# A change to a kernel

A Trainium2 kernel in Tile for eight cores. Each change is traced through the code before it is run; then its result is given, and at the end why.

## The inputs

From the reference program:

~~~python
kernel_name = 'mk_seq_preln_d2_jaxref_r8_8dbafa'
~~~

The reference program's inputs, by name, type and shape, before any split over the cores:

~~~text
L0_attn_hidden_states: bfloat16 [16, 512, 128]
L0_attn_w_attn: bfloat16 [384, 128]
L0_attn_b_attn: bfloat16 [384]
L0_attn_w_proj: bfloat16 [128, 128]
L0_attn_b_proj: bfloat16 [128]
L0_ffn_Wg: bfloat16 [128, 8]
L0_ffn_bg: bfloat16 [8]
L0_ffn_W1: bfloat16 [8, 128, 512]
L0_ffn_b1: bfloat16 [8, 512]
L0_ffn_W2: bfloat16 [8, 512, 128]
L0_ffn_b2: bfloat16 [8, 128]
L1_attn_w_Q: bfloat16 [128, 128]
L1_attn_w_K: bfloat16 [128, 128]
L1_attn_w_V: bfloat16 [128, 128]
L1_ffn_w_gate: bfloat16 [352, 128]
L1_ffn_w_up: bfloat16 [352, 128]
L1_ffn_w_down: bfloat16 [128, 352]
~~~

## The kernel

This version passes the check below.

~~~python
import ml_dtypes
import numpy as np
import concourse.bass as bass
from concourse import mybir
BF = mybir.dt.bfloat16
F32 = mybir.dt.float32
FR = mybir.dt.float32r
H16 = mybir.dt.float16
I32 = mybir.dt.int32
ALU = mybir.AluOpType
ACT = mybir.ActivationFunctionType
AX = mybir.AxisListType
NSEQ = 2
T = 512
E = 128
H = 16
NE = 8
FF = 512
IW = 352
EPS = 1e-5
SC = float(8 ** -0.5)
TIE = 1.0 - 2.0 ** -22
MAGIC = 1.5 * 2.0 ** 22
L1SHIFT = 3.0
LIM0 = 8.0 * 76.0 ** 2
LIM1 = 8.0 * 14.0 ** 2
LIM1_MEAN = 8.0 * 3.2 ** 2
WARM0, WARM1, WARM2, WARM3 = 5, 6, 1, 2
def input_shard_spec():
    return {"L0_attn_hidden_states": (("core_a", "core_b", "hbm"), None, None)}
def kernel(tc, ins, outs):
    nc = tc.nc
    out = outs[0]
    V, S, G, PE, SP = nc.vector, nc.scalar, nc.gpsimd, nc.tensor, nc.sync
    ident_np = np.eye(128, dtype=np.float32)
    hm_np = np.zeros((128, 12), np.float32)
    for p in range(128):
        hm_np[p, (p // 8) % 8] = 1.0
        hm_np[p, 8 + (p // 8) % 4] = 1.0
    const_np = np.concatenate([ident_np, hm_np, np.full((128, 4), -0.5, np.float32), np.full((128, 1), -L1SHIFT, np.float32)], axis=1)
    sel_np = np.zeros((128, 3, 128), np.float32)
    for p in range(128):
        for k in range(3):
            sel_np[p, k, 32 * k + p // 8] = 1.0
    const_d = nc.inline_tensor(const_np)
    sel_d = nc.inline_tensor(sel_np.reshape(128, 384).astype(ml_dtypes.bfloat16))
    zero_d = nc.inline_tensor(np.zeros((1, NE * FF // 2), np.float32))
    from contextlib import ExitStack
    with ExitStack() as st:
        cp = st.enter_context(tc.sbuf_pool(name="const", bufs=1))
        wk = st.enter_context(tc.sbuf_pool(name="work", bufs=2))
        pt_pool = st.enter_context(tc.sbuf_pool(name="pt", bufs=4))
        ps_sc = st.enter_context(tc.psum_pool(name="ps_sc", bufs=2))
        ps_o = st.enter_context(tc.psum_pool(name="ps_o", bufs=2))
        ps_m = st.enter_context(tc.psum_pool(name="ps_m", bufs=2))
        st.enter_context(tc.manual_schedule(engines={mybir.EngineType.PE, mybir.EngineType.Activation, mybir.EngineType.Pool}))
        def ct(shape, dt, name):
            return cp.tile(shape, dt, name=name)
        va0 = ct([128, 4, 2, 1088], FR, "va0")
        for kb in range(4):
            eng = (V, G, G, G)[kb]
            eng.memset(va0[:, kb].bitcast(F32), 0.0)
            vk = va0[:, kb].rearrange("p g (h x) -> p g h x", x=136)
            eng.memset(vk[:, 0, :, 64:72].bitcast(F32), 1.0)
            eng.memset(vk[:, 1, :, 0:8].bitcast(F32), 1.0)
        xin = ct([128, NSEQ, 4, E], BF, "xin")
        xd = ins["L0_attn_hidden_states"]
        SP.dma_start(out=xin[:, 0], in_=xd[0].rearrange("(n p) e -> p n e", p=128))
        cst = ct([128, 145], F32, "cst")
        S.dma_start(out=cst[:], in_=const_d[:])
        wa = ct([128, 3, E], BF, "wa")
        S.dma_start(out=wa[:], in_=ins["L0_attn_w_attn"].rearrange("(c p) e -> p c e", p=128))
        wp = ct([128, E], BF, "wp")
        for b in range(2):
            SP.dma_start(out=wp[:, 64 * b:64 * b + 64].rearrange("p (a c) -> p a c", a=2),
                         in_=ins["L0_attn_w_proj"].rearrange("p (a b c) -> p b a c", a=2, b=2)[:, b])
        ba = ct([128, 3], BF, "ba")
        SP.dma_start(out=ba[:], in_=ins["L0_attn_b_attn"].rearrange("(c p) -> p c", p=128))
        bvp = ct([128, 1], BF, "bvp")
        for a in range(2):
            for b in range(2):
                o = 256 + 64 * a + 32 * b
                SP.dma_start(out=bvp[64 * b + 32 * a:64 * b + 32 * a + 32, :],
                             in_=ins["L0_attn_b_attn"][o:o + 32].rearrange("(p o) -> p o", o=1))
        bpb = ct([128, E], BF, "bpb")
        SP.dma_start(out=bpb[:], in_=ins["L0_attn_b_proj"].rearrange("(o e) -> o e", o=1).broadcast_to([128, E]))
        SP.dma_start(out=xin[:, 1], in_=xd[1].rearrange("(n p) e -> p n e", p=128))
        wg = ct([128, NE], BF, "wg")
        SP.dma_start(out=wg[0:127], in_=ins["L0_ffn_Wg"][0:127, :])
        SP.dma_start(out=wg[127:128], in_=ins["L0_ffn_bg"].rearrange("(o x) -> o x", o=1))
        wgr = ct([128, NE], BF, "wgr")
        G.memset(wgr[96:128], 0.0)
        SP.dma_start(out=wgr[0:127], in_=ins["L0_ffn_Wg"][127:128, :].broadcast_to([127, NE]))
        wraw = ct([128, 2 * NE * FF], BF, "wraw")
        w1, w1r = (wraw[:, NE * FF * i:NE * FF * (i + 1)].rearrange("p (x f) -> p x f", x=NE) for i in range(2))
        SP.dma_start(out=w1[0:127], in_=ins["L0_ffn_W1"][:, 0:127, :].rearrange("x d f -> d x f"))
        SP.dma_start(out=w1[127:128], in_=ins["L0_ffn_b1"].rearrange("(o x) f -> o x f", o=1))
        SP.dma_start(out=w1r[127:128].rearrange("p x f -> p (x f)").bitcast(F32), in_=zero_d[:])
        SP.dma_start(out=w1r[0:127], in_=ins["L0_ffn_W1"][:, 127:128, :].rearrange("x d f -> d x f").broadcast_to([127, NE, FF]))
        w2 = ct([128, NE, 4, E], BF, "w2")
        for e in range(NE):
            SP.dma_start(out=w2[:, e], in_=ins["L0_ffn_W2"][e].rearrange("(c p) d -> p c d", p=128))
        b2p = ct([128, E], BF, "b2p")
        G.memset(b2p[:], 0.0)
        SP.dma_start(out=b2p[0:NE, :], in_=ins["L0_ffn_b2"][:, :])
        wqkv1 = ct([128, 3, E], BF, "wqkv1")
        for i, n in enumerate(("w_Q", "w_K", "w_V")):
            SP.dma_start(out=wqkv1[:, i], in_=ins["L1_attn_" + n][:, :])
        wf = ct([128, 1120], BF, "wf")
        G.memset(wf[96:128, IW + 256:IW + 384], 0.0)
        G.memset(wf[96:128, IW + 640:IW + 768], 0.0)
        SP.dma_start(out=wf[:, 0:IW], in_=ins["L1_ffn_w_down"][:, :])
        for k, n in enumerate(("w_gate", "w_up")):
            o = IW + 384 * k
            wd = ins["L1_ffn_" + n]
            SP.dma_start(out=wf[:, o:o + 256].rearrange("p (c e) -> p c e", c=2),
                         in_=wd[0:256, :].rearrange("(c p) e -> p c e", p=128))
            SP.dma_start(out=wf[0:96, o + 256:o + 384], in_=wd[256:352, :])
        idb = ct([128, 128], BF, "idb")
        V.tensor_copy(idb[:], cst[:, 0:128])
        idf = cst[:, 0:128]
        idh = ct([128, 128], H16, "idh")
        V.tensor_copy(idh[:], cst[:, 0:128])
        hm0, hm1 = cst[:, 128:136], cst[:, 136:140]
        mhalf = cst[:, 140:144]
        shift1 = cst[:, 144:145]
        baf = ct([128, 3], F32, "baf")
        V.tensor_copy(baf[:], ba[:])
        selb = ct([128, 3, 128], BF, "selb")
        S.dma_start(out=selb[:].rearrange("p a b -> p (a b)"), in_=sel_d[:])
        oneb = ct([16, 128], BF, "oneb")
        G.memset(oneb[:], 1.0)
        bad = ct([128, 2 * NSEQ], F32, "bad")
        kp0 = ct([16, 8], F32, "kp0")
        G.memset(kp0[:], 0.0)
        junk = ct([128, 512], BF, "junk")
        V.memset(junk[:], 0.0)
        pj = ps_sc.tile([128, 2, 512], F32, name="pj", tag="sc")
        def warm(n, w=512):
            for _ in range(n):
                PE.matmul(pj[:, 0, 0:w], junk[:, 0:128], junk[:, 0:w], start=True, stop=True)
        bkm = ct([128, 8], F32, "bkm")
        V.tensor_scalar(bkm[:], hm0, baf[:, 1:2], None, op0=ALU.mult)
        warm(WARM0)
        pw = ps_m.tile([128, 4, 128], BF, name="pw", tag="m")
        for c in range(3):
            PE.transpose(pw[:, c], wa[:, c], idb[:])
        PE.transpose(pw[:, 3], wp[:], idb[:])
        wT = ct([128, 4, 128], FR, "wT")
        S.activation(wT[:], pw[:], ACT.Copy)
        x_f = ct([128, NSEQ, 4, E], F32, "x_f")
        rst = ct([128, NSEQ, 4, H], F32, "rst")
        vv0 = va0[:].rearrange("p k g (h x) -> p k g h x", x=136)
        def ln_stats(src, nt):
            stt = wk.tile([128, nt, 6], F32, name="stt", tag="stt")
            mv = wk.tile([128, nt, 2], F32, name="mv", tag="mv")
            rs = wk.tile([128, nt], F32, name="rs", tag="rs")
            for t in range(nt):
                V.bn_stats(stt[:, t], src[:, t])
                V.bn_aggr(mv[:, t], stt[:, t])
            G.tensor_scalar(rs[:], mv[:, :, 1], EPS, None, op0=ALU.add)
            G.tensor_tensor(rs[:], rs[:], mhalf[:, 0:nt], op=ALU.pow)
            return mv, rs
        def norm_T(s, src, dt, res, const_col=False, head=False):
            mv, rs = ln_stats(src, 4)
            yield 2
            w = 127 if const_col else E
            xn = wk.tile([128, 4, E], F32 if dt == FR else dt, name="xn", tag="xn")
            if const_col:
                G.memset(xn[:, :, 127:128], 1.0)
            for t in range(4):
                V.tensor_scalar(xn[:, t, 0:w], src[:, t, 0:w], mv[:, t, 0:1], rs[:, t:t + 1],
                                op0=ALU.subtract, op1=ALU.mult)
                if t == 1:
                    yield 3
            if head:
                warm(WARM1)
            pT = ps_m.tile([128, T], F32 if dt == FR else dt, name="pT", tag="m")
            for t in range(4):
                PE.transpose(pT[:, t * 128:(t + 1) * 128], xn[:, t], idf if dt == FR else idh[:])
            xT = wk.tile([128, T], dt, name="xT", tag="xT")
            yield
            if head:
                S.activation(xT[:], pT[:], ACT.Copy)
                warm(WARM2)
            else:
                V.tensor_copy(xT[:], pT[:])
            yield 2
            res["xT"] = xT
        def qkv(s, wq, wkk, wv, dt, res, bq=None, bk=None, act_q=False):
            xT = res["xT"]
            pq = ps_m.tile([128, T], F32, name="pq", tag="m")
            PE.matmul(pq[:], wq, xT[:], start=True, stop=True)
            qT = wk.tile([128, T], dt, name="qT", tag="qT")
            pk = ps_m.tile([128, T], F32, name="pk", tag="m")
            PE.matmul(pk[:], wkk, xT[:], start=True, stop=True)
            yield
            nm = 8 if dt == FR else 4
            km = wk.tile([128, nm, T], dt, name="km", tag="km")
            kT = wk.tile([128, T], dt, name="kT", tag="kT", bufs=1)
            q2 = wk.tile([128, T], BF, name="q2", tag="q2", bufs=1)
            k2 = wk.tile([128, T], BF, name="k2", tag="k2", bufs=1)
            if act_q:
                S.activation(k2[:], pk[:], ACT.Square, bias=bk)
                S.activation(q2[:], pq[:], ACT.Square, bias=bq)
                S.activation(qT[:], pq[:], ACT.Identity, bias=bq)
                V.tensor_scalar(kT[:], pk[:], bk, None, op0=ALU.add)
            elif bq is None:
                V.tensor_copy(kT[:], pk[:])
                V.tensor_copy(qT[:], pq[:])
            else:
                V.tensor_scalar(kT[:], pk[:], bk, None, op0=ALU.add)
                V.tensor_scalar(qT[:], pq[:], bq, None, op0=ALU.add)
            mask = hm0 if dt == FR else hm1
            if not res.get("slow"):
                mk = wk.tile([128, nm], F32, name="mk", tag="mk")
                yield from check(s, 0 if dt == FR else 1, qT, kT, q2, k2, act_q, mk[:], mask)
                mask = mk[:]
            if dt == H16:
                pv = ps_m.tile([128, 4, H, 8], F32, name="pv", tag="m")
                for t in range(4):
                    PE.matmul(pv[:, t], xT[:, t * 128:(t + 1) * 128], wv, start=True, stop=True)
            for v in range(nm):
                V.tensor_scalar(km[:, v], kT[:], mask[:, v:v + 1], None, op0=ALU.mult)
                if v % 2:
                    yield
            if dt == FR:
                res["qkv"] = (qT, km, va0)
            else:
                va = wk.tile([128, 4, H, 9], H16, name="va1", tag="va1")
                G.memset(va[:, :, :, 8:9], 1.0)
                V.tensor_copy(va[:, :, :, 0:8], pv[:])
                yield
                res["qkv"] = (qT, km, va)
        def check(s, layer, qT, kT, q2, k2, squared, mk, mask):
            if not squared:
                for d, a in ((k2, kT), (q2, qT)):
                    for o in (0, 256):
                        G.tensor_tensor(d[:, o:o + 256], a[:, o:o + 256], a[:, o:o + 256], op=ALU.mult)
                        yield 2
            if layer:
                kb = wk.tile([128, 2], F32, name="kb", tag="kb")
                kb2 = wk.tile([128, 1], BF, name="kb2", tag="kb2")
                V.tensor_reduce(kb[:, 0:1], kT[:], axis=AX.X, op=ALU.add)
                V.tensor_scalar(kb[:, 1:2], kb[:, 0:1], (LIM1 / LIM1_MEAN) ** 0.5 / T, None, op0=ALU.mult)
                V.tensor_tensor(kb2[:], kb[:, 1:2], kb[:, 1:2], op=ALU.mult)
            yield 2
            pn = ps_m.tile([128, 4, 128], F32, name="pn", tag="m")
            pf = pn[:].rearrange("p a b -> p (a b)")
            PE.matmul(pf, selb[:, 1], k2[:], start=True, stop=False)
            if layer:
                PE.matmul(pf, selb[:, 2], kb2[:, 0:1].broadcast_to([128, T]), start=False, stop=False)
            PE.matmul(pf, selb[:, 0], q2[:], start=False, stop=True)
            yield
            rm = wk.tile([128, 4], F32, name="rm", tag="rm")
            V.tensor_reduce(rm[:], pn[:], axis=AX.X, op=ALU.max)
            fl = wk.tile([16, 4], BF, name="fl", tag="fl")
            pr = wk.tile([16, 4], F32, name="pr", tag="pr")
            kc = wk.tile([16, 8], F32, name="kc", tag="kc")
            if layer == 0:
                V.tensor_copy(kp0[:, 3:7], rm[32:48])
                V.tensor_tensor(kc[:, 1:7], kp0[:, 1:7], kp0[:, 0:6], op=ALU.max)
                V.tensor_tensor(kc[:, 0:4], kc[:, 3:7], kc[:, 1:5], op=ALU.max)
                V.tensor_tensor(pr[:], rm[0:16], kc[:, 0:4], op=ALU.mult)
                V.tensor_scalar(fl[:], pr[:], LIM0, None, op0=ALU.is_gt)
            else:
                V.tensor_reduce(kc[:, 0:1], rm[0:16], axis=AX.X, op=ALU.max)
                V.tensor_reduce(kc[:, 1:2], rm[32:48], axis=AX.X, op=ALU.max)
                V.tensor_copy(kc[:, 2:3], rm[64:80, 0:1])
                V.tensor_scalar(pr[:, 0:2], kc[:, 1:3], kc[:, 0:1], None, op0=ALU.mult)
                V.tensor_scalar(fl[:, 0:2], pr[:, 0:2], LIM1, None, op0=ALU.is_gt)
            yield 3
            n = 2 if layer else 4
            pc = ps_m.tile([128, 1], F32, name="pc", tag="m")
            for i in range(n):
                PE.matmul(pc[:], oneb[:], fl[:, i:i + 1], start=i == 0, stop=i == n - 1)
            yield
            V.scalar_tensor_tensor(mk, pc[:, 0:1].broadcast_to(list(mask.shape)), 0.5, mask, op0=ALU.is_lt, op1=ALU.mult)
            V.tensor_scalar(bad[:, 2 * layer + s:2 * layer + s + 1], pc[:], 0.5, None, op0=ALU.is_gt)
        def true_max(s, layer, res):
            qT, km, va = res["qkv"]
            ms = wk.tile([128, 4, H], F32, name="ms", tag="ms", bufs=1)
            n = 16 // km.shape[1]
            for qb in range(4):
                w = 128 * (qb + 1) if layer == 0 else T
                for h in range(H):
                    r = slice(128 // n * (h // (16 // n)), 128 // n * (h // (16 // n)) + 128 // n)
                    sc = ps_sc.tile([128, 512], F32, name="scm", tag="sc")
                    PE.matmul(sc[:, 0:w], qT[r, qb * 128:(qb + 1) * 128], km[r, h % (16 // n), 0:w], start=True, stop=True)
                    cp_ = wk.tile([128, T], F32, name="cpm", tag="fxn", bufs=1)
                    V.tensor_copy(cp_[:, 0:w], sc[:, 0:w])
                    if layer == 0:
                        G.affine_select(out=cp_[:, w - 128:w], in_=cp_[:, w - 128:w], pattern=[[-1, 128]],
                                        compare_op=ALU.is_ge, fill=-3e38, base=0, channel_multiplier=1)
                    V.tensor_reduce(ms[:, qb, h:h + 1], cp_[:, 0:w], axis=AX.X, op=ALU.max)
            pm = ps_m.tile([16, T], F32, name="pmx", tag="m")
            for qb in range(4):
                PE.transpose(pm[:, qb * 128:(qb + 1) * 128], ms[:, qb], idf)
            mT = wk.tile([128, T], BF, name="mT", tag="q2", bufs=1)
            V.memset(mT[:], 0.0)
            V.tensor_scalar(mT[0:16], pm[:], -1.0, None, op0=ALU.mult)
            res["mT"] = mT
        def v0(res, g):
            pv = ps_m.tile([128, 4, 8, 8], F32, name="pv0", tag="m")
            for t in range(4):
                PE.matmul(pv[:, t], res["xT"][:, t * 128:(t + 1) * 128],
                          wT[:, 2].rearrange("p (a b c) -> p a b c", a=2, b=2)[:, :, g], start=True, stop=True)
            yield
            V.tensor_copy(vv0[:, :, g, :, 64 * g:64 * g + 8], pv[:])
            res["v%d" % g] = True
            yield
        def score(dst, res, h, kb, lo, hi):
            qT, km, va = res["qkv"]
            mT = res.get("mT")
            n = 16 // km.shape[1]
            r = slice(128 // n * (h // (16 // n)), 128 // n * (h // (16 // n)) + 128 // n)
            PE.matmul(dst, km[r, h % (16 // n), kb * 128:(kb + 1) * 128], qT[r, lo:hi],
                      start=True, stop=mT is None)
            if mT is not None:
                PE.matmul(dst, idb[:, h:h + 1].broadcast_to([128, 128]), mT[:, lo:hi], start=False, stop=True)
        def units0(res, done):
            us = []
            for hf in range(2):
                box = {}
                for v in range(8):
                    for part in ((0, 1) if hf else (1,)):
                        us.append(unit0(res, box, hf, v, part, done if (v % 4, part) == (3, 1) else None))
            return us
        def unit0(res, box, hf, v, part, done):
            q0, c, g, hs = hf * 256, {}, v // 4, (v, 8 + v)
            def sco():
                c["sc"] = sc = ps_sc.tile([128, 2, 512], F32, name="sc", tag="sc")
                if part == 0:
                    for kb in range(2):
                        for j in range(2):
                            score(sc[:, j, kb * 256:kb * 256 + 256], res, hs[j], kb, 256, 512)
                else:
                    for j in range(2):
                        score(sc[:, j, 0:256], res, hs[j], 2 * hf, q0, q0 + 256)
                    for j in range(2):
                        score(sc[:, j, 256:384], res, hs[j], 2 * hf + 1, q0 + 128, q0 + 256)
            def act():
                c["pt"] = pt = pt_pool.tile([128, 2, 512], FR, name="pt0", tag="pt")
                n = 384 if part else 512
                S.activation(pt[:, :, 0:n], c["sc"][:, :, 0:n], ACT.Exp, scale=SC)
                if part:
                    dg = pt[:].rearrange("p j (a b) -> p j a b", b=256)[:, :, :, 0:128]
                    G.affine_select(out=dg, in_=dg, pattern=[[0, 2], [0, 2], [1, 128]],
                                    compare_op=ALU.is_ge, fill=0.0, base=0, channel_multiplier=-1)
            def post():
                va = res["qkv"][2]
                assert res["v%d" % g]
                if "po" not in box:
                    box["po"] = ps_o.tile([128, 2, 256], F32, name="po0", tag="o")
                po, pt = box["po"], c["pt"]
                for j in range(2):
                    h8 = 4 * j + v % 4
                    st_ = lambda kb: va[:, kb, g, h8 * 128:h8 * 128 + 128]
                    first, last = v % 4 == 0 and j == 0, v % 4 == 3 and j == 1
                    if part == 0:
                        for kb in range(2):
                            PE.matmul(po[:, g], st_(kb), pt[:, j, kb * 256:kb * 256 + 256],
                                      start=first and kb == 0, stop=False)
                    else:
                        PE.matmul(po[:, g], st_(2 * hf), pt[:, j, 0:256], start=first and hf == 0, stop=False)
                        PE.matmul(po[:, g, 128:256], st_(2 * hf + 1), pt[:, j, 256:384], start=False, stop=last)
                if done:
                    done(hf, g, box["po"])
            return sco, act, post
        def units1(res, spans, done):
            us = []
            for t0, nt in spans:
                box = {}
                for i, (g, v) in enumerate((g, v) for g in range(2) for v in range(4)):
                    hs = (8 * g + v, 8 * g + 4 + v)
                    for k2 in range(nt):
                        kbs = range(4) if nt == 1 else range(2 * k2, 2 * k2 + 2)
                        ends = (i == 0 and k2 == 0, i == 7 and k2 == nt - 1)
                        us.append(unit1(res, box, t0, nt, hs, kbs, ends, done))
            return us
        def unit1(res, box, t0, nt, hs, kbs, ends, done):
            c, n = {}, 128 * nt
            def sco():
                c["sc"] = sc = ps_sc.tile([128, 2, len(kbs), n], F32, name="sc1", tag="sc")
                for k, kb in enumerate(kbs):
                    for j in range(2):
                        score(sc[:, j, k], res, hs[j], kb, t0 * 128, t0 * 128 + n)
            def act():
                c["pt"] = pt = pt_pool.tile([128, 2, len(kbs), n], H16, name="pt1", tag="pt")
                S.activation(pt[:], c["sc"][:], ACT.Exp, scale=SC, bias=-L1SHIFT)
            def post():
                va = res["qkv"][2]
                if "po" not in box:
                    box["po"] = ps_o.tile([128, nt, H, 9], F32, name="po1", tag="o")
                po, pt = box["po"], c["pt"]
                work = [(j, k, q) for j in range(2) for k in range(len(kbs)) for q in range(nt)]
                for j, k, q in work:
                    PE.matmul(po[:, q, hs[j]], pt[:, j, k, q * 128:(q + 1) * 128], va[:, kbs[k], hs[j]],
                              start=ends[0] and (j, k, q) == work[0], stop=ends[1] and (j, k, q) == work[-1])
                if ends[1]:
                    done(t0, nt, box["po"])
            return sco, act, post
        def units_moe(s, res, done):
            us = []
            for e in range(NE):
                box = {}
                for c2 in range(2):
                    us.append(unit_moe(s, res, box, e, c2, done if (e, c2) == (NE - 1, 1) else None))
            return us
        def unit_moe(s, res, box, e, c2, done):
            c = {}
            def sco():
                c["sc"] = sc = ps_sc.tile([128, 2, T], F32, name="sch", tag="sc")
                for k in range(2):
                    ch = c2 * 2 + k
                    PE.matmul(sc[:, k], w1s[:, e, ch * 128:(ch + 1) * 128], res["xT"][:], start=True, stop=True)
            def act():
                c["h"] = h = wk.tile([128, 2, T], H16, name="hT", tag="hT", bufs=4)
                S.activation(h[:], c["sc"][:], ACT.Gelu)
            def post():
                if "py" not in box:
                    box["py"] = ps_o.tile([128, 4, E], F32, name="py", tag="o")
                py = box["py"]
                for t in range(4):
                    for k in range(2):
                        PE.matmul(py[:, t], c["h"][:, k, t * 128:(t + 1) * 128], w2[:, e, 2 * c2 + k],
                                  start=(c2, t, k) == (0, 0, 0), stop=(c2, t, k) == (1, 3, 1))
                if c2 == 1:
                    for t in range(4):
                        V.scalar_tensor_tensor(x_f[:, s, t], py[:, t], res["wt"][:, t, e:e + 1], x_f[:, s, t],
                                               op0=ALU.mult, op1=ALU.add)
                if done:
                    done()
            return sco, act, post
        bias_bc = ct([128, E], F32, "bias_bc")
        bvb = ct([128, 128], FR, "bvb")
        def bias_prep():
            V.tensor_copy(bvb[:], bvp[:, 0:1].broadcast_to([128, 128]))
            yield
            pb = ps_m.tile([128, E], F32, name="pb", tag="m")
            PE.matmul(pb[:], bvb[:], wT[:, 3], start=True, stop=True)
            yield
            V.tensor_tensor(bias_bc[:], pb[:], bpb[:], op=ALU.add)
            yield
        def pre0(s, res, act_q=False):
            yield from norm_T(s, xin[:, s], FR, res, head=act_q)
            yield from qkv(s, wT[:, 0], wT[:, 1], wT[:, 2], FR, res, baf[:, 0:1], baf[:, 1:2], act_q)
        def post0(s, hf, po):
            for t in range(2 * hf, 2 * hf + 2):
                G.tensor_tensor(x_f[:, s, t], xin[:, s, t], bias_bc[:], op=ALU.add)
            sm = wk.tile([128, 256], F32, name="sm", tag="sm")
            rr = wk.tile([128, 256], F32, name="rr", tag="rr")
            aT = wk.tile([128, 256], FR, name="aT", tag="aT")
            half = [(g, slice(64 * g, 64 * g + 64), slice(64 - 64 * g, 128 - 64 * g)) for g in range(2)]
            for g, o, z in half:
                V.tensor_copy(sm[o], po[z, g])
            yield
            V.reciprocal(rr[:], sm[:])
            yield 2
            for g, o, z in half:
                V.tensor_tensor(aT[o], po[o, g], rr[o], op=ALU.mult)
            yield 3
            pp = ps_m.tile([128, 2, E], F32, name="pp", tag="m")
            for t in range(2):
                PE.matmul(pp[:, t], aT[:, t * 128:(t + 1) * 128], wT[:, 3], start=True, stop=True)
            yield
            V.tensor_tensor(x_f[:, s, 2 * hf:2 * hf + 2], x_f[:, s, 2 * hf:2 * hf + 2], pp[:], op=ALU.add)
            yield
        w1s = ct([128, NE, FF], FR, "w1s")
        wgs = ct([128, NE], FR, "wgs")
        def moe_prep():
            V.tensor_tensor(wgs[:], wg[:], wgr[:], op=ALU.subtract)
            for e in range(NE):
                for o in (0, 256):
                    G.tensor_tensor(w1s[:, e, o:o + 256], w1[:, e, o:o + 256], w1r[:, e, o:o + 256], op=ALU.subtract)
                    yield 2
        wpad = ct([128, NSEQ, 4, 128], H16, "wpad")
        def late_init():
            G.memset(wpad[:], 0.0)
            yield
        def moe_pre(s, res):
            yield from norm_T(s, x_f[:, s], FR, res, const_col=True)
            zT = res["xT"]
            pg = ps_m.tile([128, 4, NE], F32, name="pg", tag="m")
            for t in range(4):
                PE.matmul(pg[:, t], zT[:, t * 128:(t + 1) * 128], wgs[:], start=True, stop=True)
            yield
            lg = wk.tile([128, 4, NE], F32, name="lg", tag="lg")
            V.tensor_copy(lg[:], pg[:])
            mx = wk.tile([128, 4, 8], F32, name="mx", tag="mx")
            for t in range(4):
                V.max(mx[:, t], lg[:, t])
            dl = wk.tile([128, 4], F32, name="dl", tag="dl")
            V.tensor_tensor(dl[:], mx[:, :, 0], mx[:, :, 1], op=ALU.subtract)
            yield 2
            th = wk.tile([128, 4], F32, name="th", tag="th")
            S.activation(th[:], dl[:], ACT.Tanh, scale=0.5)
            yield 2
            w2v = wk.tile([128, 4], F32, name="w2v", tag="w2v")
            V.tensor_scalar(w2v[:], th[:], -0.5, 0.5, op0=ALU.mult, op1=ALU.add)
            m1 = wk.tile([128, 4, NE], F32, name="m1", tag="m1")
            m2 = wk.tile([128, 4, NE], F32, name="m2", tag="m2")
            bc = lambda a: a.broadcast_to([128, 4, NE])
            V.tensor_tensor(m1[:], lg[:], bc(mx[:, :, 0:1]), op=ALU.is_ge)
            V.tensor_tensor(m2[:], lg[:], bc(mx[:, :, 1:2]), op=ALU.is_ge)
            V.tensor_tensor(m1[:], m1[:], bc(th[:].rearrange("p (t o) -> p t o", o=1)), op=ALU.mult)
            V.tensor_tensor(m2[:], m2[:], bc(w2v[:].rearrange("p (t o) -> p t o", o=1)), op=ALU.mult)
            wt = wk.tile([128, 4, NE], F32, name="wt", tag="wt")
            V.tensor_tensor(wt[:], m1[:], m2[:], op=ALU.add)
            V.tensor_copy(wpad[:, s, :, 0:NE], wt[:])
            res["wt"] = wt
            yield 3
            pwt = ps_m.tile([128, 4, 128], H16, name="pwt", tag="m")
            for t in range(4):
                PE.transpose(pwt[:, t], wpad[:, s, t], idh[:])
            yield
            wtT = wk.tile([128, 4, 128], H16, name="wtT", tag="wtT")
            V.tensor_copy(wtT[:], pwt[:])
            yield 2
            pb2 = ps_m.tile([128, 4, E], F32, name="pb2", tag="m")
            for t in range(4):
                PE.matmul(pb2[:, t], wtT[:, t], b2p[:], start=True, stop=True)
            yield
            V.tensor_tensor(x_f[:, s], x_f[:, s], pb2[:], op=ALU.add)
            yield
        def fp4(dst, src, nb, pool, tg):
            n = nb * 16
            v3 = lambda a: a.rearrange("p (b k) -> p b k", k=16)
            am = pool.tile([128, nb], F32, name=tg + "am", tag="fam", bufs=1)
            sc_ = pool.tile([128, nb], F32, name=tg + "sc", tag="fsc", bufs=1)
            ri = pool.tile([128, nb], F32, name=tg + "ri", tag="fri", bufs=1)
            xn = pool.tile([128, n], F32, name=tg + "xn", tag="fxn", bufs=1)
            pw_ = pool.tile([128, n], F32, name=tg + "pw", tag="fpw", bufs=1)
            b3 = lambda a: a[:].rearrange("p (b o) -> p b o", o=1).broadcast_to([128, nb, 16])
            V.tensor_reduce(am[:], v3(src), axis=AX.X, op=ALU.max, apply_absolute_value=True)
            yield
            V.tensor_scalar(sc_[:], am[:], 1.0 / 6.0, 1e-12, op0=ALU.mult, op1=ALU.max)
            V.reciprocal(ri[:], sc_[:])
            V.tensor_scalar(ri[:], ri[:], TIE, None, op0=ALU.mult)
            yield
            V.tensor_tensor(v3(xn[:]), v3(src), b3(ri), op=ALU.mult)
            yield
            V.tensor_scalar(pw_[:].bitcast(I32), xn[:].bitcast(I32), 0x7F800000, None, op0=ALU.bitwise_and)
            yield
            V.tensor_scalar(pw_[:], pw_[:], 1.0, MAGIC, op0=ALU.max, op1=ALU.mult)
            yield
            V.tensor_tensor(xn[:], xn[:], pw_[:], op=ALU.add)
            yield
            V.tensor_tensor(xn[:], xn[:], pw_[:], op=ALU.subtract)
            yield
            V.tensor_tensor(v3(dst), v3(xn[:]), b3(sc_), op=ALU.mult)
            yield
        wgu = ct([128, 2, IW], H16, "wgu")
        wdT = ct([128, 3, E], H16, "wdT")
        def ffn_prep():
            wq = ct([128, 1120], H16, "wq")
            for k in range(2):
                yield from fp4(wq[:, 560 * k:560 * k + 560], wf[:, 560 * k:560 * k + 560], 35, wk, "wf")
            yield
            for k in range(2):
                p1 = ps_m.tile([128, 384], H16, name="p1", tag="m")
                for c in range(3):
                    PE.transpose(p1[:, c * 128:(c + 1) * 128], wq[:, IW + 384 * k + c * 128:IW + 384 * k + (c + 1) * 128], idh[:])
                yield
                V.tensor_copy(wgu[:, k], p1[:, 0:IW])
                yield
            p2 = ps_m.tile([128, 3, 128], H16, name="p2", tag="m")
            for c in range(3):
                n = 128 if c < 2 else 96
                PE.transpose(p2[0:n, c], wq[:, c * 128:c * 128 + n], idh[:])
            yield
            V.tensor_copy(wdT[:, 0:2], p2[:, 0:2])
            V.tensor_copy(wdT[0:96, 2], p2[0:96, 2])
            yield
        mine = ct([128, NSEQ, 4, E], BF, "mine")
        def send(s, t0, nt):
            last = (s, t0 + nt) == (1, 4)
            o = (4 * s + t0) * 8 * E
            every = wraw[:, o:o + nt * 8 * E].rearrange("p (r f) -> p r f", r=8)
            with tc.collective(replica_groups=[list(range(8))], shared_outs=[every], sems=1) as cc:
                (recv,) = cc.sems
                cc.remote_dma_broadcast_einops(every, mine[:, s, t0:t0 + nt].rearrange("p t e -> p (t e)"),
                                               remote_sem=recv, repeat="R p f -> S p R f")
                cc.wait_inc(recv, 16, acquire=[every])
            dst = out.rearrange("(r s) (t p) e -> s t p r e", s=2, p=128)[s]
            for t in range(nt):
                for h in range(2):
                    (S if last and h else SP).dma_start(out=dst[t0 + t, :, 4 * h:4 * h + 4],
                                                        in_=every[:, 4 * h:4 * h + 4, t * E:(t + 1) * E])
        flag_m = ct([128, 8], BF, "flag_m")
        flag_e = ct([128, 8, 8], BF, "flag_e")
        flag_f = ct([128, 2], F32, "flag_f")
        flag_i = ct([128, 1], I32, "flag_i")
        def share_flag():
            V.tensor_reduce(flag_f[:, 0:1], bad[:], axis=AX.X, op=ALU.max)
            V.tensor_copy(flag_m[:], flag_f[:, 0:1].broadcast_to([128, 8]))
            yield
            with tc.collective(replica_groups=[list(range(8))], shared_outs=[flag_e[:]], sems=1) as cc:
                (recv,) = cc.sems
                cc.remote_dma_broadcast_einops(flag_e[:], flag_m[:], remote_sem=recv, repeat="R p f -> S p R f")
                cc.wait_inc(recv, 16, acquire=[flag_e[:]])
            yield 8
            V.tensor_reduce(flag_f[:, 1:2], flag_e[:].rearrange("p a b -> p (a b)"), axis=AX.X, op=ALU.max)
            V.tensor_copy(flag_i[:], flag_f[:, 1:2])
            yield
        def pre1(s, res):
            yield from norm_T(s, x_f[:, s], H16, res)
            yield from qkv(s, wqkv1[:, 0], wqkv1[:, 1], wqkv1[:, 2], H16, res)
            if s == NSEQ - 1:
                yield from share_flag()
        def post1(s, t0, nt, po):
            r = rst[:, s, t0:t0 + nt]
            V.reciprocal(r, po[:, :, :, 8])
            an = wk.tile([128, nt, E], F32, name="an1", tag="an1")
            V.tensor_tensor(an[:].rearrange("p q (h d) -> p q h d", h=H), po[:, :, :, 0:8],
                            r.rearrange("p q (h o) -> p q h o", o=1).broadcast_to([128, nt, H, 8]), op=ALU.mult)
            yield
            xh = x_f[:, s, t0:t0 + nt]
            V.tensor_tensor(xh, xh, an[:], op=ALU.add)
            yield
            yield from ffn(s, t0, nt)
        def ffn(s, t0, nt):
            mv, rs = ln_stats(x_f[:, s, t0:t0 + nt], nt)
            yield 2
            xn = wk.tile([128, nt, E], F32, name="xn3", tag="xn3", bufs=1)
            for t in range(nt):
                V.tensor_scalar(xn[:, t], x_f[:, s, t0 + t], mv[:, t, 0:1], rs[:, t:t + 1],
                                op0=ALU.subtract, op1=ALU.mult)
            yield
            xq = wk.tile([128, nt, E], H16, name="xq", tag="xq")
            yield from fp4(xq[:].rearrange("p t e -> p (t e)"), xn[:].rearrange("p t e -> p (t e)"), nt * 8, wk, "fx")
            yield 2
            px = ps_o.tile([128, nt, 128], H16, name="px", tag="o")
            for t in range(nt):
                PE.transpose(px[:, t], xq[:, t], idh[:])
            yield
            xqT = wk.tile([128, nt, 128], H16, name="xqT", tag="xqT")
            V.tensor_copy(xqT[:], px[:])
            yield
            fillh.append(ffn_h(s, t0, nt, xqT))
        def ffn_h(s, t0, nt, xqT):
            yield
            hh = wk.tile([128, nt, IW], F32, name="hh", tag="hh", bufs=1)
            for t in range(nt):
                pg = ps_m.tile([128, IW], F32, name="pgt", tag="m")
                PE.matmul(pg[:], xqT[:, t], wgu[:, 0], start=True, stop=True)
                pu = ps_m.tile([128, IW], F32, name="pup", tag="m")
                PE.matmul(pu[:], xqT[:, t], wgu[:, 1], start=True, stop=True)
                yield 1
                th = wk.tile([128, IW], F32, name="tht", tag="tht", bufs=1)
                S.activation(th[:], pg[:], ACT.Tanh, scale=0.5)
                yield
                V.scalar_tensor_tensor(th[:], th[:], 1.0, pg[:], op0=ALU.add, op1=ALU.mult)
                yield
                V.scalar_tensor_tensor(hh[:, t], th[:], 0.5, pu[:], op0=ALU.mult, op1=ALU.mult)
                yield 2
            hq = wk.tile([128, nt, IW], H16, name="hq", tag="hq")
            yield from fp4(hq[:].rearrange("p t e -> p (t e)"), hh[:].rearrange("p t e -> p (t e)"), nt * 22, wk, "fh")
            yield 2
            ph = ps_m.tile([128, nt, 3, 128], H16, name="ph", tag="m")
            for t in range(nt):
                for c in range(3):
                    n = 128 if c < 2 else 96
                    PE.transpose(ph[0:n, t, c], hq[:, t, c * 128:c * 128 + n], idh[:])
            yield 2
            hqT = wk.tile([128, nt, 3, 128], H16, name="hqT", tag="hqT")
            V.tensor_copy(hqT[:, :, 0:2], ph[:, :, 0:2])
            V.tensor_copy(hqT[0:96, :, 2], ph[0:96, :, 2])
            yield 2
            pd = ps_m.tile([128, nt, E], F32, name="pd", tag="m")
            for t in range(nt):
                for c in range(3):
                    n = 128 if c < 2 else 96
                    PE.matmul(pd[:, t], hqT[0:n, t, c], wdT[0:n, c], start=(c == 0), stop=(c == 2))
            yield
            V.tensor_tensor(mine[:, s, t0:t0 + nt], x_f[:, s, t0:t0 + nt], pd[:], op=ALU.add)
            yield
            send(s, t0, nt)
            yield
        from collections import deque
        R0, RM, R1 = ([{} for s in range(NSEQ)] for _ in range(3))
        crit, fill, fillh = deque(), deque(), deque()
        clock = [0]
        def step(q, n=1):
            while q and n:
                g = q[0]
                if wake.get(id(g), 0) > clock[0]:
                    break
                try:
                    w = next(g)
                    wake[id(g)] = clock[0] + (w or 0)
                    n -= 1
                except StopIteration:
                    wake.pop(id(g), None)
                    q.popleft()
        def drain(q):
            while q:
                clock[0] += 100
                step(q, 1)
        wake = {}
        def after0(s):
            def done(hf, g, po):
                if hf == 1 and s == 0:
                    crit.append(v0(R0[1], g)) if g == 0 else crit.appendleft(v0(R0[1], g))
                if g == 1:
                    crit.append(post0(s, hf, po))
                    if hf == 1:
                        crit.append(moe_pre(s, RM[s]))
            return done
        def after1(s):
            return lambda t0, nt, po: fill.append(post1(s, t0, nt, po))
        stages = [
            (units0(R0[0], after0(0)), [pre0(1, R0[1])], [late_init(), moe_prep()]),
            (units0(R0[1], after0(1)), [], []),
            (units_moe(0, RM[0], lambda: crit.append(pre1(0, R1[0]))), [], [ffn_prep()]),
            (units_moe(1, RM[1], lambda: crit.append(pre1(1, R1[1]))), [], []),
            (units1(R1[0], ((0, 2), (2, 2)), after1(0)), [], []),
            (units1(R1[1], ((0, 2), (2, 1), (3, 1)), after1(1)), [], []),
        ]
        for _ in pre0(0, R0[0], act_q=True):
            pass
        warm(WARM3)
        LAG = 2
        pend = deque()
        first = True
        for k, (us, cr, fi) in enumerate(stages):
            if first:
                us[0][0]()
                first = False
            crit.extend(cr)
            fill.extend(fi)
            for i, u in enumerate(us):
                if i + 1 < len(us):
                    us[i + 1][0]()
                elif k + 1 < len(stages):
                    drain(crit)
                    stages[k + 1][0][0][0]()
                clock[0] += 1
                u[1]()
                if k == 0 and i < 2:
                    for _ in v0(R0[0], i):
                        pass
                    if i == 1:
                        for _ in bias_prep():
                            pass
                pend.append(u[2])
                if len(pend) > LAG:
                    pend.popleft()()
                step(crit, 2)
                step(fillh, 4)
                if k > 1 or i >= 8:
                    step(fill, 6 if k >= 4 else 1)
        while pend:
            pend.popleft()()
        while crit or fill or fillh:
            clock[0] += 1
            step(crit)
            step(fillh, 3)
            step(fill, 4)
        def run(gen):
            for _ in gen:
                pass
        def run_units(us):
            for u in us:
                for f in u:
                    f()
        unsafe = nc.values_load(flag_i[0:1, 0:1], min_val=0, max_val=1)
        with tc.If(unsafe > 0):
            for s in range(NSEQ):
                r0, rm_, r1 = {"slow": True}, {}, {"slow": True}
                run(pre0(s, r0))
                run(v0(r0, 0))
                run(v0(r0, 1))
                true_max(s, 0, r0)
                run_units(units0(r0, lambda hf, g, po: run(post0(s, hf, po)) if g else None))
                run(moe_pre(s, rm_))
                run_units(units_moe(s, rm_, None))
                run(norm_T(s, x_f[:, s], H16, r1))
                run(qkv(s, wqkv1[:, 0], wqkv1[:, 1], wqkv1[:, 2], H16, r1))
                true_max(s, 1, r1)
                def finish(t0, nt, po):
                    run(post1(s, t0, nt, po))
                    while fillh:
                        run(fillh.popleft())
                run_units(units1(r1, ((0, 2), (2, 2)), finish))
~~~

## The check

Each version is built for the chip and then run in the instruction-level simulator with its race detector on. The run must end, and the outputs must be finite and agree with the reference within bounds. A version can fail by a data race, a semaphore race, a deadlock, NaN or inf, wrong values, a read of memory that it has not written, or a refusal by the build. The simulator fills memory that was never written with NaN and refuses most reads of bytes that still belong to an earlier tile. Tile gives a tile its slot at its first write; tiles of one tag take their slots in the order in which the code first writes them, while other ready work may be reordered; a deadlock over slots is found when the kernel is built. The race detector takes semaphore waits and drains, with what follows from them, as order. Queue order serves between TensorE's matmuls and transposes, except in the row-tile case below; on another engine it does not order a compute instruction's write after an earlier compute instruction's read, whatever the distance. It also counts as data races, when nothing orders them, two engines on one PSUM bank and 32-partition quadrant, reads included; two matmuls from different row tiles of one tiling mode into one bank and quadrant; and two Pool instructions in which different Q7 cores both read or both write the same 16 partitions, the cores being counted from each operand's start partition. A wait on an engine's compute instruction covers its earlier compute instructions. Most reads of SBUF or PSUM bytes last written under another tensor's name are refused, padding included.

## Change 1, to the kernel above

~~~diff
--- before.py
+++ after.py
@@ -19,7 +19,7 @@
 IW = 352
 EPS = 1e-5
 SC = float(8 ** -0.5)
-TIE = 1.0 - 2.0 ** -22
+TIE = 1.0 + 2.0 ** -22
 MAGIC = 1.5 * 2.0 ** 22
 L1SHIFT = 3.0
 LIM0 = 8.0 * 76.0 ** 2
@@ -133,8 +133,9 @@
         bad = ct([128, 2 * NSEQ], F32, "bad")
         kp0 = ct([16, 8], F32, "kp0")
         G.memset(kp0[:], 0.0)
-        junk = ct([128, 512], BF, "junk")
-        V.memset(junk[:], 0.0)
+        x_f = ct([128, NSEQ, 4, E], F32, "x_f")
+        junk = x_f[:, 1].rearrange("p t e -> p (t e)").bitcast(BF)[:, 0:512]
+        V.memset(junk, 0.0)
         pj = ps_sc.tile([128, 2, 512], F32, name="pj", tag="sc")
         def warm(n, w=512):
             for _ in range(n):
@@ -148,7 +149,6 @@
         PE.transpose(pw[:, 3], wp[:], idb[:])
         wT = ct([128, 4, 128], FR, "wT")
         S.activation(wT[:], pw[:], ACT.Copy)
-        x_f = ct([128, NSEQ, 4, E], F32, "x_f")
         rst = ct([128, NSEQ, 4, H], F32, "rst")
         vv0 = va0[:].rearrange("p k g (h x) -> p k g h x", x=136)
         def ln_stats(src, nt):
@@ -523,23 +523,23 @@
             yield
             V.tensor_tensor(x_f[:, s], x_f[:, s], pb2[:], op=ALU.add)
             yield
-        def fp4(dst, src, nb, pool, tg):
+        def fp4(dst, src, nb, pool, tg, M=V):
             n = nb * 16
             v3 = lambda a: a.rearrange("p (b k) -> p b k", k=16)
-            am = pool.tile([128, nb], F32, name=tg + "am", tag="fam", bufs=1)
-            sc_ = pool.tile([128, nb], F32, name=tg + "sc", tag="fsc", bufs=1)
-            ri = pool.tile([128, nb], F32, name=tg + "ri", tag="fri", bufs=1)
+            am = pool.tile([128, nb], F32, name=tg + "am", tag=("fx" if tg == "fx" else "f") + "am", bufs=1)
+            sc_ = pool.tile([128, nb], F32, name=tg + "sc", tag=("fx" if tg == "fx" else "f") + "sc", bufs=1)
+            ri = pool.tile([128, nb], F32, name=tg + "ri", tag=("fx" if tg == "fx" else "f") + "ri", bufs=1)
             xn = pool.tile([128, n], F32, name=tg + "xn", tag="fxn", bufs=1)
-            pw_ = pool.tile([128, n], F32, name=tg + "pw", tag="fpw", bufs=1)
+            pw_ = pool.tile([128, n], F32, name=tg + "pw", tag=("fx" if tg == "fx" else "f") + "pw", bufs=1)
             b3 = lambda a: a[:].rearrange("p (b o) -> p b o", o=1).broadcast_to([128, nb, 16])
             V.tensor_reduce(am[:], v3(src), axis=AX.X, op=ALU.max, apply_absolute_value=True)
             yield
+            V.tensor_scalar(ri[:], am[:], TIE / 6.0, 1e-12, op0=ALU.mult, op1=ALU.max)
             V.tensor_scalar(sc_[:], am[:], 1.0 / 6.0, 1e-12, op0=ALU.mult, op1=ALU.max)
-            V.reciprocal(ri[:], sc_[:])
-            V.tensor_scalar(ri[:], ri[:], TIE, None, op0=ALU.mult)
-            yield
-            V.tensor_tensor(v3(xn[:]), v3(src), b3(ri), op=ALU.mult)
-            yield
+            V.reciprocal(ri[:], ri[:])
+            yield
+            M.tensor_tensor(v3(xn[:]), v3(src), b3(ri), op=ALU.mult)
+            yield 1 if M is V else 2
             V.tensor_scalar(pw_[:].bitcast(I32), xn[:].bitcast(I32), 0x7F800000, None, op0=ALU.bitwise_and)
             yield
             V.tensor_scalar(pw_[:], pw_[:], 1.0, MAGIC, op0=ALU.max, op1=ALU.mult)
@@ -548,8 +548,8 @@
             yield
             V.tensor_tensor(xn[:], xn[:], pw_[:], op=ALU.subtract)
             yield
-            V.tensor_tensor(v3(dst), v3(xn[:]), b3(sc_), op=ALU.mult)
-            yield
+            M.tensor_tensor(v3(dst), v3(xn[:]), b3(sc_), op=ALU.mult)
+            yield 1 if M is V else 2
         wgu = ct([128, 2, IW], H16, "wgu")
         wdT = ct([128, 3, E], H16, "wdT")
         def ffn_prep():
@@ -616,20 +616,21 @@
                             r.rearrange("p q (h o) -> p q h o", o=1).broadcast_to([128, nt, H, 8]), op=ALU.mult)
             yield
             xh = x_f[:, s, t0:t0 + nt]
-            V.tensor_tensor(xh, xh, an[:], op=ALU.add)
-            yield
-            yield from ffn(s, t0, nt)
-        def ffn(s, t0, nt):
+            M = V if (s, t0 + nt) == (1, 4) else G
+            M.tensor_tensor(xh, xh, an[:], op=ALU.add)
+            yield
+            yield from ffn(s, t0, nt, M)
+        def ffn(s, t0, nt, M):
             mv, rs = ln_stats(x_f[:, s, t0:t0 + nt], nt)
             yield 2
             xn = wk.tile([128, nt, E], F32, name="xn3", tag="xn3", bufs=1)
             for t in range(nt):
-                V.tensor_scalar(xn[:, t], x_f[:, s, t0 + t], mv[:, t, 0:1], rs[:, t:t + 1],
+                M.tensor_scalar(xn[:, t], x_f[:, s, t0 + t], mv[:, t, 0:1], rs[:, t:t + 1],
                                 op0=ALU.subtract, op1=ALU.mult)
             yield
             xq = wk.tile([128, nt, E], H16, name="xq", tag="xq")
-            yield from fp4(xq[:].rearrange("p t e -> p (t e)"), xn[:].rearrange("p t e -> p (t e)"), nt * 8, wk, "fx")
-            yield 2
+            yield from fp4(xq[:].rearrange("p t e -> p (t e)"), xn[:].rearrange("p t e -> p (t e)"), nt * 8, wk, "fx", M)
+            yield 3
             px = ps_o.tile([128, nt, 128], H16, name="px", tag="o")
             for t in range(nt):
                 PE.transpose(px[:, t], xq[:, t], idh[:])
@@ -637,8 +638,8 @@
             xqT = wk.tile([128, nt, 128], H16, name="xqT", tag="xqT")
             V.tensor_copy(xqT[:], px[:])
             yield
-            fillh.append(ffn_h(s, t0, nt, xqT))
-        def ffn_h(s, t0, nt, xqT):
+            fillh.append(ffn_h(s, t0, nt, xqT, M))
+        def ffn_h(s, t0, nt, xqT, M):
             yield
             hh = wk.tile([128, nt, IW], F32, name="hh", tag="hh", bufs=1)
             for t in range(nt):
@@ -655,8 +656,8 @@
                 V.scalar_tensor_tensor(hh[:, t], th[:], 0.5, pu[:], op0=ALU.mult, op1=ALU.mult)
                 yield 2
             hq = wk.tile([128, nt, IW], H16, name="hq", tag="hq")
-            yield from fp4(hq[:].rearrange("p t e -> p (t e)"), hh[:].rearrange("p t e -> p (t e)"), nt * 22, wk, "fh")
-            yield 2
+            yield from fp4(hq[:].rearrange("p t e -> p (t e)"), hh[:].rearrange("p t e -> p (t e)"), nt * 22, wk, "fh", M)
+            yield 3
             ph = ps_m.tile([128, nt, 3, 128], H16, name="ph", tag="m")
             for t in range(nt):
                 for c in range(3):
~~~

### Trace

1. The diff, hunk by hunk.
   - `TIE` becomes `1.0 + 2.0 ** -22`.
   - `x_f` is created earlier. `junk` becomes a BF view of the first half of `x_f[:, 1]`, and V zeroes it.
   - The later `x_f = ct(...)` line goes.
   - `fp4` gains `M=V`. The tags of `am`, `sc_`, `ri` and `pw_` split into `fx…` for "fx" and `f…` for the rest. `xn` keeps tag "fxn", bufs=1, for all callers. `ri` is now the reciprocal of `am*TIE/6`. The first multiply and (next hunk) the last one move to engine `M`, with yields of 1 or 2.
   - `post1` picks `M = V if (s, t0 + nt) == (1, 4) else G`, and the residual add runs on `M`.
   - `ffn` normalises on `M` and passes `M` on; the yield after `fp4` becomes 3.
   - `ffn_h` receives `M`, and its `fp4` uses it; the yield after becomes 3.

2. TIE. Before, `ri = (1/sc)*(1-2^-22)`; now `ri = 1/(am*(1+2^-22)/6)`. In units of 2^-26, 1/6 is 11184810.67 and the new constant rounds to 11184813, so the shift is about 2.09e-7. Three roundings of at most 6e-8 each follow (product, reciprocal, multiply by `src`), 1.8e-7 in all. A tie still falls on the lower side. The floor 1e-12 still guards the reciprocal. The values hold.

3. junk. `x_f[:, 1]` is 512 contiguous F32 per partition, hence 1024 BF, and 0:512 is taken. `V.memset(junk, 0.0)` writes exactly what `warm` reads, under the same tensor. The last `warm(WARM3)` is emitted before any unit. `post0(1, …)` later writes every element with `G.tensor_tensor(x_f[:, s, t], …)`, and Tile tracks that write after the PE reads. Nothing reads the zeros as data.

4. Operands on Pool. The G operations take `xh`, `an`, `xn`, `src`, `ri`, `sc_` and `mv`/`rs` pointer scalars, all in SBUF. The Trainium skill's PSUM page forbids GpSimd any PSUM operand; `pp`, `po`, `pg` and `pu` stay with V. Legal there.

5. Slots of the split tags. `fill` and `fillh` are each served from the front only, so "fx" calls follow one another and "fh" calls follow one another. `fxam`, `fxsc`, `fxri` and `fxpw` belong to one queue. `fam`, `fsc`, `fri` and `fpw` serve "wf" (23 steps at one a unit over stages 2 and 3, so finished before stage 4) and "fh". No crossing on those. `fxn` is still common to "fx" and "fh", with one slot.

6. Does an "fx" call ever emit its `xn` write between an "fh" call's `xn` write and its last read of it? This matters because `manual_schedule` names PE, Activation and Pool: Pool runs in emission order, whereas V was free to be reordered. The clock of stages 4 and 5 is walked through.
   - Stage 4 has 32 units for spans (0,2),(2,2). A post lags two units, so unit 15's post runs at i=17 and appends `post1(0,0,2)`. With `step(fill, 6)`: i=17 three yields, the last `yield 2`. i=19: normalise, am, ri/sc, G writes `xn`, `yield 2`. i=21: and, max, add, sub, G writes `dst`, `yield 2`. i=23: `yield 3`. i=26: transposes, `xqT`, then `fillh.append`. This call is alone on "fxn".
   - `fillh`, four steps a unit: i=27 the opening yield, then the t=0 matmuls, `yield 1`. i=28: tanh, two products, `yield 2`. i=30: t=1 matmuls, `yield 1`. i=31: tanh, products, `yield 2`. Next wake is two units on, stage 5 i=1.

7. `drain(crit)` at the end of stage 4 could disturb this. `pre1(1)` is appended at stage 4 i=1; its wakes run 3, 6, 8, 10, 12, 14, 16, 18, 21, 22, 23, and `yield 8` in `share_flag` lands on 31. So `drain` at i=31 adds hundreds to the clock before that unit's steps. Both `fillh` wakes are set from the clock after the jump, since i=31's own work comes later in the iteration. The relative times of step 6 stand.

8. Stage 5, i=1. The post of stage 4's unit 31 runs and appends `post1(0,2,2)`, whose M is G because (0,4) is not (1,4). Then `step(fillh, 4)`: "fh" am, then ri/sc, then `M.tensor_tensor(v3(xn[:]), …)` with M=G, `yield 2`. Here "fh" takes the single "fxn" slot. Then `step(fill, 6)`: reciprocal and `an`, G add, statistics, `yield 2`.

9. Stage 5, i=3. Both wake. `step(fillh, 4)` spends its four steps on the mask, max, add and sub of "fh" and stops at the yield after `subtract`. The last multiply `M.tensor_tensor(v3(dst), v3(xn[:]), b3(sc_), …)` is not emitted. `step(fill, 6)` then emits G's normalise (two), V's am, V's ri/sc, and G's `xn` write of the second "fx" call. Only at i=4 does "fh" emit its last G multiply.

10. Pool order is therefore: "fh" `xn` write; normalises; "fx" `xn` write; "fh" `dst` multiply. The third needs the "fxn" slot, which is released after all accesses of the "fh" `xn`, the fourth among them. The fourth stands behind the third on an engine kept in emission order. Each waits on the other. In the code before, all these multiplies were on V, which is not in the manual set.

11. Could the slot pass the other way, with "fx" using it first? Tiles of one tag are first written in code order, and "fh" wrote at i=1, "fx" at i=3. So no other order is open, and bufs=1 leaves no second slot. The cycle depends on no timing.

12. Weighing: the arithmetic, the `junk` view and the Pool operands hold. The cycle on "fxn" follows from the emission order at stage 5, i=1 to 4, and should be met while the schedule is built, before any value is computed. The forecast is a deadlock over slots.

Verdict before the run: it deadlocks (chance of passing: 4 in 100).

### Result

The version deadlocked.

~~~text
concourse.bass_interp.DeadlockException: Deadlock detected!
Tile fxxn_2497 (needed by I-2503, InstTensorTensor from kernel.py::541) is waiting for a slot of tag 'fxn' of pool 'work' (bufs=1); all of that tag's slots are held by fhxn_2435.
If the tiles on a line above must be live at the same time, raise bufs= for their tag or give some of them another tag.
Core 0, ins I-2519, InstTensorTensor from kernel.py::551 deadlocked waiting for instruction I-2503, InstTensorTensor from kernel.py::541 to start in instruction I-2519
Core 0, ins I-2535, InstTensorScalarPtr from kernel.py::543 deadlocked waiting for instruction I-2503, InstTensorTensor from kernel.py::541 to complete in instruction I-2535
Core 0, ins I-2536, InstTensorScalarPtr from kernel.py::545 deadlocked waiting for instruction I-2535, InstTensorScalarPtr from kernel.py::543 to complete in instruction I-2536
Core 0, ins I-2537, InstTensorTensor from kernel.py::547 deadlocked waiting for instruction I-2536, InstTensorScalarPtr from kernel.py::545 to complete in instruction I-2537
Core 0, ins I-2537, InstTensorTensor from kernel.py::547 deadlocked waiting for instruction I-2503, InstTensorTensor from kernel.py::541 to complete in instruction I-2537
Core 0, ins I-2537, InstTensorTensor from kernel.py::547 deadlocked waiting for instruction I-2535, InstTensorScalarPtr from kernel.py::543 to complete in instruction I-2537
Core 0, ins I-2538, InstTensorTensor from kernel.py::549 deadlocked waiting for instruction I-2537, InstTensorTensor from kernel.py::547 to complete in instruction I-2538
Core 0, ins I-2538, InstTensorTensor from kernel.py::549 deadlocked waiting for instruction I-2536, InstTensorScalarPtr from kernel.py::545 to complete in instruction I-2538
Core 0, ins I-2538, InstTensorTensor from kernel.py::549 deadlocked waiting for instruction I-2503, InstTensorTensor from kernel.py::541 to complete in instruction I-2538
Core 0, ins I-2539, InstTensorTensor from /opt
~~~

## Trying a fix

Steps 9 and 10 found this fault: fxxn_2497, first written by I-2503 (line 541), waits for the one "fxn" slot, held by fhxn_2435, whose last reader I-2519 (line 551) stands behind I-2503. A repair must give the "fx" xn another slot; splitting its tag also keeps both multiplies on Pool.

~~~diff
--- before.py
+++ after.py
@@ -530,5 +530,5 @@
             sc_ = pool.tile([128, nb], F32, name=tg + "sc", tag=("fx" if tg == "fx" else "f") + "sc", bufs=1)
             ri = pool.tile([128, nb], F32, name=tg + "ri", tag=("fx" if tg == "fx" else "f") + "ri", bufs=1)
-            xn = pool.tile([128, n], F32, name=tg + "xn", tag="fxn", bufs=1)
+            xn = pool.tile([128, n], F32, name=tg + "xn", tag="fxxn" if tg == "fx" else "fxn", bufs=1)
             pw_ = pool.tile([128, n], F32, name=tg + "pw", tag=("fx" if tg == "fx" else "f") + "pw", bufs=1)
             b3 = lambda a: a[:].rearrange("p (b o) -> p b o", o=1).broadcast_to([128, nb, 16])
~~~

With its own tag, the "fx" xn waits only for earlier "fx" calls, whose Pool multiplies are emitted first; "wf", "fh" and the fallback's cpm stay on "fxn". No other single-slot tag is shared by the two queues. The new slot costs 1 KiB per partition, bringing a hand count to about 206.7 KiB of roughly 208. That narrow margin, and a fault hidden behind the deadlock, are the remaining risks. Chance of passing: 83 in 100.

The patched version passed the check.

The run confirms the tag split; the patched version was not run on a chip. The patch cures the fault, with no added order and no part of the change given up, for another 1 KiB per partition. Raising `bufs` on "fxn" to 2 would instead cost 2.75 KiB per partition, the size of the "fh" `xn`, and the same hand count then comes to about 208.4 KiB, past the roughly 208. That a repair "must" give the "fx" xn another slot is too strong: emitting the last "fh" multiply ahead of the "fx" write, or leaving the "fh" multiplies on V, would also open the cycle. "No other single-slot tag is shared by the two queues" is false: "fam", "fsc", "fri" and "fpw" serve `ffn_prep` from `fill` and "fh" from `fillh`, at separate times.

## Why change 1 failed

The rule comes from the code: on an engine in `manual_schedule`, a write that waits for a slot must not be emitted ahead of a use that the slot's release needs. "fxn" has bufs=1 and Pool is in that set. In the kernel before, the same sharing stood, but the multiplies were on V, outside the set, and with that version's yields the "fh" one was emitted ahead of the next "fx" write.

On a chip. The build stops while the instructions are being ordered, so no program exists and nothing reaches a chip.

The trace in hindsight. Step 9 decided it: the four `fillh` steps at i=3 end after `subtract`. Steps 10 and 11 turn that order into the cycle.

Step 7 has one false claim: "Both `fillh` wakes are set from the clock after the jump". The wake from `yield 1` at i=30 is set before `drain(crit)` runs at i=31; only the `yield 2` wake set at i=31 follows the jump. The earlier one is due at 31 anyway, so the order stands.

These counts hold on recount: 23 steps for `ffn_prep` and 32 units in stage 4. Step 2's rounding and step 3's `junk` view lie in lines that the patched version keeps.

To carry over. When a change moves work onto an engine kept in emission order, walk the interleaving of generators that share a tag, and count its slots. Check that no first write on that engine that must wait for a slot is emitted ahead of work on the same engine that the slot's release needs.
